# A change to a kernel

A Trainium2 kernel in Tile for eight cores. Each change is traced through the code before it is run; then its result is given, and at the end why.

## The inputs

From the reference program:

~~~python
kernel_name = 'mk_adaln_d1_jaxref_r8_30023c'
~~~

The reference program's inputs, by name, type and shape, before any split over the cores:

~~~text
L0_attn_inputs: bfloat16 [2, 1024, 512]
L0_attn_conv_w: bfloat16 [3, 512, 384]
L0_attn_conv_b: bfloat16 [384]
L0_attn_wq: bfloat16 [128, 16, 64]
L0_attn_bq: bfloat16 [16, 64]
L0_attn_wk: bfloat16 [128, 16, 64]
L0_attn_bk: bfloat16 [16, 64]
L0_attn_wv: bfloat16 [128, 16, 64]
L0_attn_bv: bfloat16 [16, 64]
L0_attn_wo: bfloat16 [16, 64, 128]
L0_attn_bo: bfloat16 [128]
L0_attn_proj_w: bfloat16 [128, 512]
L0_attn_proj_b: bfloat16 [512]
L0_ffn_base_w: bfloat16 [512, 512]
L0_ffn_base_b: bfloat16 [512]
L0_ffn_A: bfloat16 [64, 512]
L0_ffn_B: bfloat16 [16, 512, 64]
L0_ffn_router_w: bfloat16 [16, 512]
L0_c: bfloat16 [2, 512]
L0_wmod: bfloat16 [512, 3072]
~~~

## The kernel

This version passes the check below.

~~~python
import numpy as np
import concourse.bass as bass
from concourse import mybir
BF = mybir.dt.bfloat16
F32 = mybir.dt.float32
OP = mybir.AluOpType
AF = mybir.ActivationFunctionType
AX = mybir.AxisListType
NEG = -1e30
EPS = 1e-5
ALL = ("core_a", "core_b", "hbm")
def input_shard_spec():
    return {
        "L0_wmod": (None, ALL),
        "L0_ffn_B": (ALL, None, None),
        "L0_ffn_base_w": (ALL, None),
    }
def kernel(tc, ins, outs):
    nc = tc.nc
    ins = {k: v[:] for k, v in ins.items()}
    out = outs[0][:].flatten_outer_dims()
    x_d = ins["L0_attn_inputs"].flatten_outer_dims()
    with (
        tc.sbuf_pool(name="w", bufs=1) as wp,
        tc.sbuf_pool(name="a", bufs=2) as ap_,
        tc.psum_pool(name="ps", bufs=1) as pp,
    ):
        def W(name, shape, dt=BF):
            return wp.tile(shape, dt, name=name)
        def PS(tag, shape, dt=F32):
            return pp.tile(shape, dt, name=tag, tag=tag)
        def T(name, shape, dt=BF):
            return ap_.tile(shape, dt, name=name)
        everym = W("everym", [128, 8, 6], F32)
        everw = W("everw", [128, 8, 768])
        every = W("every", [128, 2, 8, 512])
        with tc.collective(
            replica_groups=[list(range(8))], shared_outs=[everym[:], everw[:], every[:]], sems=8
        ) as cc:
            with tc.manual_schedule(engines={mybir.EngineType.PE, mybir.EngineType.SP}):
                build(tc, nc, ins, out, x_d, W, PS, T, everym, everw, every, cc)
def build(tc, nc, ins, out, x_d, W, PS, T, everym, everw, every, cc):
    g = nc.gpsimd
    pe = nc.tensor
    ve = nc.vector
    ac = nc.scalar
    ac.preload_act_table_set("natural_log_exp_and_others")
    c_sb = W("c_sb", [128, 2, 4])
    ac.dma_start(out=c_sb[:], in_=ins["L0_c"].rearrange("b (p k) -> p b k", p=128))
    wm = W("wm", [128, 4, 384])
    wm_d = ins["L0_wmod"].rearrange("(p k) n -> p k n", p=128)
    ac.dma_start(out=wm[:, 0:2], in_=wm_d[:, 0:2])
    batch = ve.partition_id() // 4
    pid = nc.sync.partition_id()
    x_sb = W("x_sb", [128, 2, 512])
    for b in range(2):
        nc.sync.dma_start(out=x_sb[:, b], in_=x_d[bass.ds(pid * 256 + b * 128, 128), :])
    nc.sync.dma_start(out=wm[:, 2:4], in_=wm_d[:, 2:4])
    cw = W("cw", [128, 3, 4, 384])
    cw_d = ins["L0_attn_conv_w"].rearrange("t (k p) n -> p t k n", p=128)
    nc.sync.dma_start(out=cw[:, 1], in_=cw_d[:, 1])
    xh = W("xh", [2, 512])
    nc.sync.dma_start(out=xh[0:1, :], in_=x_d[bass.ds((pid * 256 + 2047) % 2048, 1), :])
    nc.sync.dma_start(out=xh[1:2, :], in_=x_d[bass.ds((pid * 256 + 256) % 2048, 1), :])
    tab = np.ones((8, 2), np.float32)
    tab[[0, 4], 0] = 0.0
    tab[[3, 7], 1] = 0.0
    tab_d = nc.inline_tensor(tab, name="halo_mask")
    hm = W("hm", [128, 2], F32)
    nc.sync.dma_start(out=hm[:], in_=tab_d[bass.ds(pid, 1), :].broadcast_to([128, 2]))
    late_loads = []
    def late(**kw):
        late_loads.append(nc.sync.dma_start(**kw))
    late(out=cw[:, 0], in_=cw_d[:, 0])
    Bm = W("Bm", [128, 4, 2, 64])
    B_d = ins["L0_ffn_B"].rearrange("e (c p) r -> e p c r", p=128)
    for e in range(2):
        late(out=Bm[:, :, e], in_=B_d[e])
    bw = W("bw", [64, 512])
    late(out=bw[:], in_=ins["L0_ffn_base_w"])
    late(out=cw[:, 2], in_=cw_d[:, 2])
    rows = W("rows", [36, 128])
    g.dma_start(out=rows[0:3, :], in_=ins["L0_attn_conv_b"].flatten().rearrange("(c p) -> c p", p=128))
    g.dma_start(out=rows[3:11, :], in_=ins["L0_attn_bq"].rearrange("(c h) e -> c (h e)", h=2))
    g.dma_start(out=rows[11:19, :], in_=ins["L0_attn_bk"].rearrange("(c h) e -> c (h e)", h=2))
    g.dma_start(out=rows[19:27, :], in_=ins["L0_attn_bv"].rearrange("(c h) e -> c (h e)", h=2))
    g.dma_start(out=rows[27:28, :], in_=ins["L0_attn_bo"].flatten().rearrange("(c p) -> c p", p=128))
    g.dma_start(out=rows[28:32, :], in_=ins["L0_ffn_base_b"].flatten().rearrange("(c p) -> c p", p=128))
    g.dma_start(out=rows[32:36, :], in_=ins["L0_attn_proj_b"].flatten().rearrange("(c p) -> c p", p=128))
    a2 = W("a2", [128, 512])
    late(out=a2[0:64, :], in_=ins["L0_ffn_A"])
    late(out=a2[64:128, :], in_=ins["L0_ffn_A"])
    rw = W("rw", [16, 512])
    late(out=rw[:], in_=ins["L0_ffn_router_w"])
    wq = W("wq", [128, 1024])
    wk = W("wk", [128, 1024])
    wv = W("wv", [128, 1024])
    late(out=wq[:], in_=ins["L0_attn_wq"].rearrange("d h e -> d (h e)"))
    late(out=wk[:], in_=ins["L0_attn_wk"].rearrange("d h e -> d (h e)"))
    late(out=wv[:], in_=ins["L0_attn_wv"].rearrange("d h e -> d (h e)"))
    pw = W("pw", [128, 512])
    nc.sync.dma_start(out=pw[:], in_=ins["L0_attn_proj_w"])
    wo = W("wo", [128, 8, 128])
    nc.sync.dma_start(out=wo[:], in_=ins["L0_attn_wo"].rearrange("h e w -> (h e) w").rearrange("(c p) w -> p c w", p=128))
    zero = W("zero", [128, 512])
    ve.memset(zero[:], 0.0)
    def diag(name, val, base=0.0, op=OP.not_equal):
        t = W(name, [128, 128])
        ve.memset(t[:], base)
        g.affine_select(out=t[:], in_=t[:], pattern=[[-1, 128]], compare_op=op, fill=val, base=0, channel_multiplier=1)
        return t
    ident = diag("ident", 1.0)
    nident = diag("nident", -1.0)
    mq = diag("mq", NEG, op=OP.is_ge)
    mk = W("mk", [128, 128])
    ve.memset(mk[:], 0.0)
    g.affine_select(out=mk[:], in_=mk[:], pattern=[[1, 128]], compare_op=OP.is_ge, fill=NEG, base=0, channel_multiplier=-1)
    vaug = W("vaug", [128, 2, 16, 65])
    ve.memset(vaug[:, :, :, 64:65], 1.0)
    epst = W("epst", [128, 1], F32)
    ve.memset(epst[:], EPS)
    def warm(n, cols):
        ps = PS("o", [128, 512])
        for _ in range(n):
            pe.matmul(ps[:, 0:cols], zero[:, 0:128], zero[:, 0:cols], start=True, stop=True)
    warm(9, 512)
    region = tc.manual_schedule(engines={mybir.EngineType.DVE})
    region.__enter__()
    sg = W("sg", [128, 2, 4], F32)
    ac.activation(out=sg[:], in_=c_sb[:], func=AF.Exp, scale=-1.0)
    ve.tensor_scalar(out=sg[:], in0=sg[:], scalar1=1.0, scalar2=None, op0=OP.add)
    ve.reciprocal(out=sg[:], in_=sg[:])
    sc = W("sc", [128, 2, 4])
    ve.tensor_tensor(out=sc[:], in0=sg[:], in1=c_sb[:], op=OP.mult)
    ps = PS("m0", [128, 3, 2])
    for j in range(3):
        for k in range(4):
            pe.matmul(ps[:, j, :], wm[:, k, j * 128:(j + 1) * 128], sc[:, :, k], start=(k == 0), stop=(k == 3))
    mps = ps
    def send_mod():
        msg = W("msg", [128, 6], F32)
        ve.tensor_copy(out=msg[:], in_=mps[:].rearrange("p j b -> p (j b)"))
        inc = cc.remote_dma_broadcast_einops(everym[:], msg[:], remote_sem=cc.sems[0], repeat="R p f -> S p R f")
        cc.wait_inc(cc.sems[0], inc, acquire=[everym[:]])
    def rstd(rs, var, n):
        ac.activation(out=rs, in_=var, func=AF.Ln, bias=epst[0:n])
        ac.activation(out=rs, in_=rs, func=AF.Exp, scale=-0.5)
    def normed(dst, src, mean, rs):
        ve.tensor_scalar(out=dst, in0=src, scalar1=mean, scalar2=rs, op0=OP.subtract, op1=OP.mult)
    warm(4, 256)
    xn = W("xn", [128, 2, 512])
    mvs = []
    for b in range(2):
        st = T("st", [128, 6], F32)
        mv = T("mv", [128, 2], F32)
        rs = T("rs", [128, 1], F32)
        bn = ve.bn_stats(out=st[:], in_=x_sb[:, b, :])
        if b == 1:
            send_mod()
            tc.add_manual_dep(
                late_loads[0].ins, bn.ins.name,
                mybir.DependencyInfo(mybir.DependencyClass.Sync, mybir.DependencyReason.SCHED_ONLY),
                reason="keeps the DMA queues free for the modulation exchange")
        ve.bn_aggr(out=mv[:], in_=st[:])
        rstd(rs[:], mv[:, 1:2], 128)
        mvs.append((mv, rs))
    xT = [PS("s%d" % kk, [128, 2, 256], BF) for kk in range(2)]
    for b in range(2):
        normed(xn[:, b, :], x_sb[:, b, :], mvs[b][0][:, 0:1], mvs[b][1][:])
        for k in range(4):
            pe.transpose(xT[k // 2][:, k % 2, b * 128:(b + 1) * 128], xn[:, b, k * 128:(k + 1) * 128], ident[:])
        if b == 0:
            warm(2, 256)
    th = W("th", [128, 4, 2], F32)
    ev = everym[:].rearrange("p r (j b) -> p (r j) b", b=2)
    modc = W("modc", [128, 6, 4], F32)
    ve.tensor_copy(out=modc[:].rearrange("p v k -> p (v k)"), in_=ev[:, :, bass.ds(batch, 1)].rearrange("p g o -> p (g o)"))
    ve.tensor_scalar(out=modc[:, 1:5:3, :], in0=modc[:, 1:5:3, :], scalar1=1.0, scalar2=None, op0=OP.add)
    hT = W("hT", [128, 4, 258])
    for k in (0, 2, 1, 3):
        dst = hT[:, k, 1:257]
        src = xT[k // 2][:, k % 2, :]
        if k < 2:
            ve.tensor_scalar(out=dst, in0=src, scalar1=modc[:, 1, k:k + 1], scalar2=modc[:, 0, k:k + 1], op0=OP.mult, op1=OP.add)
        else:
            ac.activation(out=dst, in_=src, func=AF.Identity, scale=modc[:, 1, k:k + 1], bias=modc[:, 0, k:k + 1])
    xnh = W("xnh", [2, 512])
    sth = W("sth", [2, 6], F32)
    mvh = W("mvh", [2, 2], F32)
    rsh = W("rsh", [2, 1], F32)
    ve.bn_stats(out=sth[:], in_=xh[:])
    ve.bn_aggr(out=mvh[:], in_=sth[:])
    rstd(rsh[:], mvh[:, 1:2], 2)
    normed(xnh[:], xh[:], mvh[:, 0:1], rsh[:])
    region.__exit__(None, None, None)
    qkv = W("qkv", [128, 3, 256])
    cps = [PS(t, [128, 256]) for t in ("m0", "m1", "o")]
    warm_done = [0]
    def conv(t, gs):
        for gq in gs:
            for k in (0, 2, 1, 3):
                pe.matmul(cps[gq][:], cw[:, t, k, gq * 128:(gq + 1) * 128], hT[:, k, t:t + 256], start=(t == 1 and k == 0), stop=(t == 2 and k == 3))
    def ffn_weights():
        wmsg = W("wmsg", [128, 768])
        tw = PS("t0", [128, 768], BF)
        for c in range(4):
            pe.transpose(tw[:, c * 128:(c + 1) * 128], Bm[:, c].rearrange("p e r -> p (e r)"), ident[:])
        for k in range(4):
            pe.transpose(tw[:, 512 + k * 64:576 + k * 64], bw[:, k * 128:(k + 1) * 128], ident[0:64, 0:64])
        ac.mul(wmsg[:, 0:512], tw[:, 0:512], 0.5)
        ac.copy(out=wmsg[:, 512:768], in_=tw[:, 512:768])
        inc = cc.remote_dma_broadcast_einops(everw[:], wmsg[:], remote_sem=cc.sems[1], repeat="R p f -> S p R f")
        cc.wait_inc(cc.sems[1], inc, acquire=[everw[:]])
    gcol = W("gcol", [128, 4, 4])
    pwg = W("pwg", [128, 512])
    gbb = W("gbb", [128, 512], F32)
    gbias = W("gbias", [128, 512], F32)
    bo2 = W("bo2", [128, 1], F32)
    AT = W("AT", [128, 4, 128])
    RT = W("RT", [128, 4, 16])
    def gate_cols():
        gates = modc[:, 2:6:3, :]
        gs = W("gs", [128, 2, 4], F32)
        ga_ = W("ga_", [128, 2, 4], F32)
        gf = W("gf", [128, 2, 4], F32)
        ve.tensor_scalar(out=gs[:], in0=gates, scalar1=0.0, scalar2=2.0, op0=OP.is_ge, op1=OP.mult)
        ve.scalar_tensor_tensor(out=ga_[:], in0=gs[:], scalar=-1.0, in1=gates, op0=OP.add, op1=OP.mult)
        ve.tensor_scalar(out=ga_[:], in0=ga_[:], scalar1=0.25, scalar2=None, op0=OP.max)
        ve.scalar_tensor_tensor(out=gf[:], in0=gs[:], scalar=-1.0, in1=ga_[:], op0=OP.add, op1=OP.mult)
        ve.tensor_copy(out=gcol[:, 0:2], in_=gf[:])
        ve.tensor_tensor(out=gcol[:, 2], in0=gf[:, 1], in1=cols[:, 28:32], op=OP.mult)
        ve.tensor_tensor(out=gcol[:, 3], in0=gf[:, 0], in1=cols[:, 32:36], op=OP.mult)
    def gate_rows(i, tag="m1"):
        ps = PS(tag, [128, 512])
        for k in range(4):
            pe.matmul(ps[:, k * 128:(k + 1) * 128], gcol[:, i, k:k + 1].broadcast_to([128, 128]), ident[:], start=True, stop=True)
        return ps
    def prep_proj():
        ps = gate_rows(0, "t0")
        gab = W("gab", [128, 512])
        ac.copy(out=gab[:], in_=ps[:])
        g.tensor_tensor(out=pwg[:], in0=pw[:], in1=gab[:], op=OP.mult)
    def prep_gb():
        ps = gate_rows(1, "s0")
        ac.copy(out=gbb[:], in_=ps[:])
        ps = gate_rows(2, "s1")
        ve.tensor_copy(out=gbias[:], in_=ps[:])
    def prep_bo():
        ps = PS("m1", [128, 1])
        for c in range(8):
            pe.matmul(ps[:], wo[:, c, :], colb[:, 19 + c:20 + c], start=(c == 0), stop=(c == 7))
        ve.tensor_tensor(out=bo2[:], in0=ps[:], in1=cols[:, 27:28], op=OP.add)
    def prep_router():
        tp = PS("t1", [128, 4, 144], BF)
        for k in range(4):
            pe.transpose(tp[:, k, 0:128], a2[:, k * 128:(k + 1) * 128], ident[:])
        for k in range(4):
            pe.transpose(tp[:, k, 128:144], rw[:, k * 128:(k + 1) * 128], ident[0:16, 0:16])
        ac.copy(out=AT[:], in_=tp[:, :, 0:128])
        ac.copy(out=RT[:], in_=tp[:, :, 128:144])
    conv(1, (0, 1))
    tph = PS("t0", [128, 4, 2], BF)
    for k in range(4):
        pe.transpose(tph[:, k, :], xnh[:, k * 128:(k + 1) * 128], ident[0:2, 0:2])
    tpb = PS("t1", [128, 36], BF)
    pe.transpose(tpb[:], rows[:], ident[0:36, 0:36])
    conv(1, (2,))
    ve.tensor_tensor(out=th[:], in0=tph[:], in1=modc[:, 1].unsqueeze(2).broadcast_to([128, 4, 2]), op=OP.mult)
    ve.tensor_tensor(out=th[:], in0=th[:], in1=modc[:, 0].unsqueeze(2).broadcast_to([128, 4, 2]), op=OP.add)
    ve.tensor_tensor(out=hT[:, :, 0:258:257], in0=th[:], in1=hm[:, 0:2].unsqueeze(1).broadcast_to([128, 4, 2]), op=OP.mult)
    cols = W("cols", [128, 36], F32)
    ve.tensor_copy(out=cols[:], in_=tpb[:])
    colb = W("colb", [128, 36])
    ve.tensor_copy(out=colb[:], in_=cols[:])
    conv(0, range(3))
    ffn_weights()
    gate_cols()
    prep_gb()
    prep_proj()
    conv(2, range(3))
    ac.activation(out=qkv[:, 0, :], in_=cps[0][:], func=AF.Identity, bias=cols[:, 0:1])
    ve.tensor_scalar(out=qkv[:, 1, :], in0=cps[1][:], scalar1=cols[:, 1:2], scalar2=None, op0=OP.add)
    ac.activation(out=qkv[:, 2, :], in_=cps[2][:], func=AF.Identity, bias=cols[:, 2:3])
    prep_router()
    qh = W("qh", [128, 8, 256])
    kh = W("kh", [128, 8, 256])
    hb = [0]
    def head_pair(dst, w, src, bias0, j, on_act):
        tag = ("s0", "s1", "t0", "t1", "m0", "m1")[hb[0] % 6]
        hb[0] += 1
        ps = PS(tag, [128, 2, 256])
        for i in range(2):
            c = 2 * j + i
            pe.matmul(ps[:, i, :], w[:, c * 128:(c + 1) * 128], qkv[:, src, :], start=True, stop=True)
        if on_act:
            for i in range(2):
                c = 2 * j + i
                ac.activation(out=dst[:, c, :], in_=ps[:, i, :], func=AF.Identity, bias=cols[:, bias0 + c:bias0 + c + 1])
        else:
            ve.tensor_tensor(
                out=dst[:, 2 * j:2 * j + 2, :], in0=ps[:],
                in1=cols[:, bias0 + 2 * j:bias0 + 2 * j + 2].unsqueeze(2).broadcast_to([128, 2, 256]), op=OP.add)
    def v_heads(b):
        ps = PS("o", [128, 2, 512])
        for hf in range(2):
            pe.matmul(ps[:, hf, :], qkv[:, 2, b * 128:(b + 1) * 128], wv[:, hf * 512:(hf + 1) * 512], start=True, stop=True)
        for hf in range(2):
            ac.copy(out=vaug[:, b, hf * 8:(hf + 1) * 8, 0:64], in_=ps[:, hf].rearrange("p (h e) -> p h e", e=64))
    OT = W("OT", [128, 2, 8, 128])
    units = [(b, hf) for b in range(2) for hf in range(2)]
    sps, tps, ms, pbs, ops = {}, {}, {}, {}, {}
    def tokens(u):
        b, hf = units[u]
        return slice(b * 128, (b + 1) * 128), hf
    def mask_s(u):
        sps[u] = [PS("s%d" % par, [128, 4, 128]) for par in range(2)]
        for par in range(2):
            pe.matmul(sps[u][par][:], ident[:], mq[:].unsqueeze(1).broadcast_to([128, 4, 128]), start=True, stop=False, skip_group_check=True)
    def qk_s(u):
        tb, hf = tokens(u)
        for i in range(4):
            for par in range(2):
                r = slice(par * 64, par * 64 + 64)
                pe.matmul(sps[u][par][:, i, :], qh[r, 4 * hf + i, tb], kh[r, 4 * hf + i, tb], start=False, stop=True, skip_group_check=True)
        ms[u] = [T("m%d" % par, [128, 4]) for par in range(2)]
        for par in range(2):
            ve.tensor_reduce(out=ms[u][par][:], in_=sps[u][par][:], op=OP.max, axis=AX.X)
    def qk_t(u):
        tb, hf = tokens(u)
        tps[u] = [PS("t%d" % par, [128, 4, 128]) for par in range(2)]
        for i in range(4):
            for par in range(2):
                r = slice(par * 64, par * 64 + 64)
                pe.matmul(tps[u][par][:, i, :], kh[r, 4 * hf + i, tb], qh[r, 4 * hf + i, tb], start=(i == 0), stop=False, skip_group_check=True)
        if u == 3:
            for par in range(2):
                pe.matmul(tps[u][par][:], ident[:], mk[:].unsqueeze(1).broadcast_to([128, 4, 128]), start=False, stop=False, skip_group_check=True)
    def sub_max(u):
        pbs[u] = [T("p%d" % par, [128, 4, 128]) for par in range(2)]
        for par in range(2):
            t, p = tps[u][par], pbs[u][par]
            for i in range(4):
                pe.matmul(t[:, i, :], ms[u][par][:, i:i + 1].broadcast_to([128, 128]), nident[:], start=False, stop=True, skip_group_check=True)
            ac.activation(out=p[:], in_=t[:], func=AF.Exp, scale=0.125)
            if u == 3:
                continue
            g.affine_select(out=p[:], in_=p[:], pattern=[[0, 4], [1, 128]], compare_op=OP.is_ge, fill=0.0, base=0, channel_multiplier=-1)
    def pv(u):
        b, hf = units[u]
        o = PS("o", [128, 2, 512])
        ov = o[:, :, 0:260].rearrange("p a (i e) -> p a i e", e=65)
        for par in range(2):
            for i in range(4):
                pe.matmul(ov[:, par, i, :], pbs[u][par][:, i, :], vaug[:, b, 8 * hf + 2 * i + par, :], start=True, stop=True)
        rc = T("rc", [128, 2, 4, 1], F32)
        ve.reciprocal(out=rc[:], in_=ov[:, :, :, 64:65])
        o_sb = T("o_sb", [128, 4, 2, 64])
        ve.tensor_tensor(out=o_sb[:].rearrange("p i a e -> p a i e"), in0=ov[:, :, :, 0:64], in1=rc[:].broadcast_to([128, 2, 4, 64]), op=OP.mult)
        ops[u] = o_sb
    def o_t(u):
        b, hf = units[u]
        tp = PS("m0", [128, 4, 128], BF)
        for i in range(4):
            pe.transpose(tp[:, i, :], ops[u][:, i].rearrange("p a e -> p (a e)"), ident[:])
        ac.copy(out=OT[:, b, 4 * hf:4 * hf + 4, :], in_=tp[:])
    out_sb = [[W("out_sb%d%d" % (b, n), [128, 256]) for n in range(2)] for b in range(2)]
    F = [dict(), dict()]
    def f_x(b):
        x1 = F[b]["x1"] = PS("s%d" % b, [128, 512])
        pe.matmul(x1[:], ident[:], x_sb[:, b, :], start=True, stop=False, skip_group_check=True)
        for k in range(4):
            pe.matmul(x1[:, k * 128:(k + 1) * 128], gcol[:, 3, k:k + 1].broadcast_to([128, 128]), ident[:], start=False, stop=False, skip_group_check=True)
    def f_wo(b):
        ps = PS("m1", [128, 128])
        for c in range(8):
            pe.matmul(ps[:], wo[:, c, :], OT[:, b, c, :], start=(c == 0), stop=(c == 7))
        oT = F[b]["oT"] = T("oT", [128, 128])
        ac.activation(out=oT[:], in_=ps[:], func=AF.Identity, bias=bo2[:])
    def f_x1(b):
        x1 = F[b]["x1"]
        pe.matmul(x1[:], F[b]["oT"][:], pwg[:], start=False, stop=True, skip_group_check=True)
        st = T("st2", [128, 6], F32)
        ve.bn_stats(out=st[:], in_=x1[:])
        mv2 = T("mv2", [128, 2], F32)
        ve.bn_aggr(out=mv2[:], in_=st[:])
        rs = T("rs2", [128, 1], F32)
        rstd(rs[:], mv2[:, 1:2], 128)
        xn2 = F[b]["xn2"] = T("xn2", [128, 512])
        normed(xn2[:], x1[:], mv2[:, 0:1], rs[:])
        x1s = F[b]["x1s"] = T("x1s", [128, 512], F32)
        ac.copy(out=x1s[:], in_=x1[:])
        g.tensor_tensor(out=x1s[:], in0=x1s[:], in1=gbias[:], op=OP.add)
    def f_h2(b):
        tp = [PS("t%d" % kk, [128, 2, 128], BF) for kk in range(2)]
        for k in range(4):
            pe.transpose(tp[k // 2][:, k % 2, :], F[b]["xn2"][:, k * 128:(k + 1) * 128], ident[:])
        h2 = F[b]["h2"] = T("h2", [128, 4, 128])
        for k in range(4):
            src = tp[k // 2][:, k % 2, :]
            if k < 2:
                ve.tensor_scalar(out=h2[:, k, :], in0=src, scalar1=modc[:, 4, k:k + 1], scalar2=modc[:, 3, k:k + 1], op0=OP.mult, op1=OP.add)
            else:
                ac.activation(out=h2[:, k, :], in_=src, func=AF.Identity, scale=modc[:, 4, k:k + 1], bias=modc[:, 3, k:k + 1])
    def f_router(b):
        h2 = F[b]["h2"]
        lg = PS(("m0", "t0")[b], [128, 16])
        for k in range(4):
            pe.matmul(lg[:], h2[:, k, :], RT[:, k, :], start=(k == 0), stop=(k == 3))
        rp = PS(("m1", "t1")[b], [128, 128])
        for k in range(4):
            pe.matmul(rp[:], AT[:, k, :], h2[:, k, :], start=(k == 0), stop=(k == 3))
        resT = F[b]["resT"] = T("resT", [128, 128])
        ac.copy(out=resT[:], in_=rp[:])
        top = T("top", [128, 8], F32)
        ve.max(out=top[:], in_=lg[:])
        ngm = T("ngm", [128, 1], F32)
        ve.tensor_scalar(out=ngm[:], in0=top[:, 0:1], scalar1=-1.0, scalar2=None, op0=OP.mult)
        ex = T("ex", [128, 16], F32)
        ac.activation(out=ex[:], in_=lg[:], func=AF.Exp, bias=ngm[:])
        k1 = T("k1", [128, 16], F32)
        ve.tensor_scalar(out=k1[:], in0=lg[:], scalar1=top[:, 1:2], scalar2=None, op0=OP.is_ge)
        kp = T("kp", [128, 16], F32)
        ve.tensor_scalar(out=kp[:], in0=k1[:], scalar1=1e-6, scalar2=None, op0=OP.add)
        dn = T("dn", [128, 1], F32)
        we = T("we", [128, 16], F32)
        ve.scalar_tensor_tensor(out=we[:], in0=ex[:], scalar=1.0, in1=kp[:], op0=OP.mult, op1=OP.mult, accum_out=dn[:])
        ve.reciprocal(out=dn[:], in_=dn[:])
        cmb = F[b]["cmb"] = T("cmb", [128, 16])
        ve.scalar_tensor_tensor(out=cmb[:], in0=ex[:], scalar=dn[:], in1=k1[:], op0=OP.mult, op1=OP.mult)
    def f_base(b):
        if b == 0:
            o = PS("o", [128, 2, 512])
            F[b]["y"] = [o[:, n, 0:256] for n in range(2)]
        else:
            F[b]["y"] = [PS("s%d" % n, [128, 256])[:] for n in range(2)]
        for n in range(2):
            for k in range(4):
                pe.matmul(F[b]["y"][n], F[b]["h2"][:, k, :], everw[:, 4 * n:4 * n + 4, 512 + k * 64:576 + k * 64], start=(k == 0), stop=False)
    def f_gate(b):
        G = F[b]["G"] = [T("G%d" % hf, [128, 4, 128]) for hf in range(2)]
        rb = F[b]["resT"][:].unsqueeze(1).broadcast_to([128, 4, 128])
        for hf in range(2):
            cp = PS("m%d" % hf, [128, 4, 128])
            for jj in range(4):
                for i in range(2):
                    e = 8 * hf + 2 * jj + i
                    pe.matmul(cp[64 * i:64 * i + 64, jj, :], F[b]["cmb"][:, e:e + 1].broadcast_to([128, 64]), ident[:], start=True, stop=True)
            if hf == 0:
                for q in range(2):
                    ve.tensor_tensor(out=G[hf][:, 2 * q:2 * q + 2], in0=cp[:, 2 * q:2 * q + 2], in1=rb[:, 2 * q:2 * q + 2], op=OP.mult)
            else:
                cs = T("cs", [128, 4, 128])
                ac.copy(out=cs[:], in_=cp[:])
                ve.tensor_tensor(out=G[hf][:], in0=cs[:], in1=rb, op=OP.mult)
    def f_y(b, n):
        y = F[b]["y"][n]
        cs = slice(n * 256, (n + 1) * 256)
        for j in range(8):
            pe.matmul(y, F[b]["G"][j // 4][:, j % 4, :], everw[:, j, cs], start=False, stop=(j == 7))
        yg = T("yg", [128, 256], F32)
        ve.tensor_tensor(out=yg[:], in0=y, in1=gbb[:, cs], op=OP.mult)
        ve.tensor_tensor(out=out_sb[b][n][:], in0=yg[:], in1=F[b]["x1s"][:, cs], op=OP.add)
    for j in range(2):
        head_pair(qh, wq, 0, 3, j, j == 1)
    for j in range(2):
        head_pair(kh, wk, 1, 11, j, j == 1)
    mask_s(0)
    qk_s(0)
    for j in range(2, 4):
        head_pair(qh, wq, 0, 3, j, True)
    for j in range(2, 4):
        head_pair(kh, wk, 1, 11, j, j == 3)
    v_heads(0)
    mask_s(1)
    qk_s(1)
    qk_t(0)
    sub_max(0)
    v_heads(1)
    mask_s(2)
    qk_s(2)
    qk_t(1)
    sub_max(1)
    pv(0)
    mask_s(3)
    qk_s(3)
    qk_t(2)
    sub_max(2)
    pv(1)
    o_t(0)
    prep_bo()
    f_x(0)
    qk_t(3)
    sub_max(3)
    o_t(1)
    pv(2)
    f_wo(0)
    f_x(1)
    o_t(2)
    pv(3)
    f_x1(0)
    o_t(3)
    f_wo(1)
    f_h2(0)
    f_x1(1)
    f_router(0)
    f_base(0)
    f_h2(1)
    f_gate(0)
    f_router(1)
    f_y(0, 0)
    f_y(0, 1)
    f_gate(1)
    f_base(1)
    f_y(1, 0)
    f_y(1, 1)
    pieces = []
    for b in range(2):
        parts = b + 1
        for n in range(2):
            for q in range(parts):
                pieces.append((b, slice(n * 256, (n + 1) * 256), n, slice(q * (128 // parts), (q + 1) * (128 // parts)), cc.sems[2 + len(pieces)]))
    for arm in tc.SwitchCoreId([mybir.EngineType.Pool], n=128):
        if arm.logical % 8 != 0:
            for b, cs, n, pr, sem in pieces:
                cc.remote_dma_broadcast_einops(every[pr, b, :, cs], out_sb[b][n][pr, :], remote_sem=sem, repeat="R p f -> S p R f")
    outv = out.rearrange("(r b p) d -> b p r d", r=8, b=2)
    for b, cs, n, pr, sem in pieces:
        cc.wait_inc(sem, 14, acquire=[every[pr, b, :, cs]])
        if pr.start == 0:
            nc.scalar.dma_start(out=out[b * 128:(b + 1) * 128, cs], in_=out_sb[b][n][:])
        nc.sync.dma_start(out=outv[b][pr, 1:8, cs], in_=every[pr, b, 1:8, cs])
~~~

## The check

Each version is built for the chip and then run in the instruction-level simulator with its race detector on. The run must end, and the outputs must be finite and agree with the reference within bounds. A version can fail by a data race, a semaphore race, a deadlock, NaN or inf, wrong values, a read of memory that it has not written, or a refusal by the build. The simulator fills memory that was never written with NaN and refuses most reads of bytes that still belong to an earlier tile. Tile gives a tile its slot at its first write; tiles of one tag take their slots in the order in which the code first writes them, while other ready work may be reordered; a deadlock over slots is found when the kernel is built.

## Change 1, to the kernel above

~~~diff
--- before.py
+++ after.py
@@ -50,7 +50,6 @@
     wm = W("wm", [128, 4, 384])
     wm_d = ins["L0_wmod"].rearrange("(p k) n -> p k n", p=128)
     ac.dma_start(out=wm[:, 0:2], in_=wm_d[:, 0:2])
-    batch = ve.partition_id() // 4
     pid = nc.sync.partition_id()
     x_sb = W("x_sb", [128, 2, 512])
     for b in range(2):
@@ -126,6 +125,7 @@
     warm(9, 512)
     region = tc.manual_schedule(engines={mybir.EngineType.DVE})
     region.__enter__()
+    batch = ve.partition_id() // 4
     sg = W("sg", [128, 2, 4], F32)
     ac.activation(out=sg[:], in_=c_sb[:], func=AF.Exp, scale=-1.0)
     ve.tensor_scalar(out=sg[:], in0=sg[:], scalar1=1.0, scalar2=None, op0=OP.add)
@@ -193,8 +193,9 @@
     rstd(rsh[:], mvh[:, 1:2], 2)
     normed(xnh[:], xh[:], mvh[:, 0:1], rsh[:])
     region.__exit__(None, None, None)
+    warm(8, 256)
     qkv = W("qkv", [128, 3, 256])
-    cps = [PS(t, [128, 256]) for t in ("m0", "m1", "o")]
+    cps = [PS(t, [128, 256]) for t in ("m0", "m1", "s0")]
     warm_done = [0]
     def conv(t, gs):
         for gq in gs:
@@ -241,7 +242,7 @@
         ac.copy(out=gab[:], in_=ps[:])
         g.tensor_tensor(out=pwg[:], in0=pw[:], in1=gab[:], op=OP.mult)
     def prep_gb():
-        ps = gate_rows(1, "s0")
+        ps = gate_rows(1, "o")
         ac.copy(out=gbb[:], in_=ps[:])
         ps = gate_rows(2, "s1")
         ve.tensor_copy(out=gbias[:], in_=ps[:])
@@ -258,13 +259,14 @@
             pe.transpose(tp[:, k, 128:144], rw[:, k * 128:(k + 1) * 128], ident[0:16, 0:16])
         ac.copy(out=AT[:], in_=tp[:, :, 0:128])
         ac.copy(out=RT[:], in_=tp[:, :, 128:144])
-    conv(1, (0, 1))
+    conv(1, (0, 1, 2))
+    warm(6, 256)
     tph = PS("t0", [128, 4, 2], BF)
     for k in range(4):
         pe.transpose(tph[:, k, :], xnh[:, k * 128:(k + 1) * 128], ident[0:2, 0:2])
     tpb = PS("t1", [128, 36], BF)
     pe.transpose(tpb[:], rows[:], ident[0:36, 0:36])
-    conv(1, (2,))
+    warm(3, 256)
     ve.tensor_tensor(out=th[:], in0=tph[:], in1=modc[:, 1].unsqueeze(2).broadcast_to([128, 4, 2]), op=OP.mult)
     ve.tensor_tensor(out=th[:], in0=th[:], in1=modc[:, 0].unsqueeze(2).broadcast_to([128, 4, 2]), op=OP.add)
     ve.tensor_tensor(out=hT[:, :, 0:258:257], in0=th[:], in1=hm[:, 0:2].unsqueeze(1).broadcast_to([128, 4, 2]), op=OP.mult)
@@ -519,13 +521,14 @@
         for n in range(2):
             for q in range(parts):
                 pieces.append((b, slice(n * 256, (n + 1) * 256), n, slice(q * (128 // parts), (q + 1) * (128 // parts)), cc.sems[2 + len(pieces)]))
-    for arm in tc.SwitchCoreId([mybir.EngineType.Pool], n=128):
+    outv = out.rearrange("(r b p) d -> b p r d", r=8, b=2)
+    for arm in tc.SwitchCoreId([mybir.EngineType.Pool, mybir.EngineType.SP], n=128):
         if arm.logical % 8 != 0:
             for b, cs, n, pr, sem in pieces:
                 cc.remote_dma_broadcast_einops(every[pr, b, :, cs], out_sb[b][n][pr, :], remote_sem=sem, repeat="R p f -> S p R f")
-    outv = out.rearrange("(r b p) d -> b p r d", r=8, b=2)
-    for b, cs, n, pr, sem in pieces:
-        cc.wait_inc(sem, 14, acquire=[every[pr, b, :, cs]])
-        if pr.start == 0:
-            nc.scalar.dma_start(out=out[b * 128:(b + 1) * 128, cs], in_=out_sb[b][n][:])
-        nc.sync.dma_start(out=outv[b][pr, 1:8, cs], in_=every[pr, b, 1:8, cs])
+        else:
+            for b, cs, n, pr, sem in pieces:
+                if pr.start == 0:
+                    nc.sync.dma_start(out=out[b * 128:(b + 1) * 128, cs], in_=out_sb[b][n][:])
+                cc.wait_inc(sem, 14, acquire=[every[pr, b, :, cs]])
+                nc.sync.dma_start(out=outv[b][pr, 1:8, cs], in_=every[pr, b, 1:8, cs])
~~~

### Trace

1. The diff, hunk by hunk.
   - `batch = ve.partition_id() // 4` moves to just after `region.__enter__()`.
   - `warm(8, 256)` is added after `region.__exit__`: a new tile of tag "o", never read.
   - The third tile of `cps` changes tag from "o" to "s0".
   - `prep_gb` takes `gate_rows(1, "o")` instead of "s0".
   - `conv(1, ...)` runs its three groups in one call, followed by `warm(6, 256)`. `warm(3, 256)` stands where `conv(1, (2,))` was.
   - `outv` is built before the switch. The switch covers Pool and SP. Waits and stores move into its `else` arm, and the own-row store changes from `nc.scalar` to `nc.sync`.

2. `batch`: does every reader come after the new line? The only reader is `ev[:, :, bass.ds(batch, 1)]` in the `modc` copy, a `ve` instruction later in the same DVE region. The register belongs to the engine that uses it, and the division by 4 still gives 0 for cores 0-3 and 1 for cores 4-7.

3. PSUM total. The tags are m0, m1, s0, s1, t0, t1 at one 2 KiB bank each. "o" is two banks because of `PS("o", [128, 2, 512])`. That is 8 banks, the number the Trainium skill gives on its PSUM page. `cps[2]` is 256 × 4 = 1024 bytes, inside the s0 bank, and `gate_rows` is 2048 bytes, inside "o".

4. Slot order on "s0". Earlier tile: `xT[0]`, BF [128, 2, 256], 1024 bytes. It is written by the transposes and read by the two `ve.tensor_scalar` writes of `hT` for k = 0 and 1. Next tile: `cps[2]`, first written by `conv(1, (0, 1, 2))` at gq = 2, k = 0.
   - Could the wait for `xT[0]` close a cycle? Those reads need only `modc` and the transposes, all earlier in the code. `cps[2]` itself reads `hT[:, 0, 1:257]`, which those reads produce. No cycle forms.
   - After it, `head_pair` with `hb[0] = 0` takes s0. Its matmul reads `qkv[:, 0]`, and its slot waits for `ac.activation(out=qkv[:, 2, :], in_=cps[2][:]...)`. That needs `conv(2, range(3))`, already earlier on PE. The chain runs forward only.

5. Slot order on "o". The order is warm(9), warm(4), warm(2), warm(8), warm(6), warm(3), gate_rows(1), `v_heads(0)`. The warm tiles have only PE writers, so each releases when its matmuls end. gate_rows(1) is read by `ac.copy(out=gbb[:], in_=ps[:])`, which depends on nothing later. With PE in manual order, the first writes follow the printed order. Had `cps[2]` stayed on "o", the added warm(6) would have waited on a tile still accumulating. The move to s0 removes that.

6. Do other users of s0 overlap the live `cps[2]`? Between conv(1) and conv(2) the code opens the warm tiles (o), tph (t0), tpb (t1), tw (t0), gate_rows on o, s1 and t0. None takes s0, m0 or m1. "s1" held `xT[1]`, read by the two `ac.activation` writes of `hT`, before gate_rows(2).

7. Accumulation flags. For each gq, `start` fires at t = 1, k = 0, the first in order (0, 2, 1, 3), and `stop` at t = 2, k = 3. The Trainium skill says a first matmul clears the written bits of the whole bank on the quadrants it writes. Three groups are open at once, in m0, m1 and s0, three different banks. The warm matmuls use `start=True` in the "o" banks only, so they clear none of those bits.

8. Halo. conv(1) reads columns 1..256 of `hT`; the edges 0 and 257 are written by the `tensor_tensor` into `hT[:, :, 0:258:257]`. conv(0) reads 0..255 and comes after that write in the code; conv(2) reads 2..257. All columns have writers.

9. Final switch, sends. Pieces: b = 0 gives two with 128 rows, b = 1 gives four with 64 rows, six in all on `cc.sems[2]` to `cc.sems[7]`; sems = 8 suffices. Ranks 1..7 send each piece. Seven senders at 2 each give the 14 that `wait_inc` names, as the unchanged constant requires.

10. Core 0 in the `else` arm. First trip: store `out_sb[0][0]` into rows 0-127, wait sem 2 for 14, store slots 1..7. The third trip (b = 1, rows 0-63) stores all 128 own rows, since `out_sb[1][0]` is whole. The fourth (rows 64-127) skips that store. The sixth waits sem 7. Own rows go to r = 0 and remote rows to `outv[b][pr, 1:8, cs]`, so the destinations are disjoint and cover all rows. SP may issue these DMAs, and bf16 to bf16 needs no cast.
    - Could core 0 block its own senders? It sends nothing here, and its earlier broadcasts precede the switch. Ranks 1..7 do not wait for core 0's stores.

11. Cores 1..7. They no longer wait on sems 2..7, and no longer write `out`. Was their `out` ever right? The passing code stored each core's own `out_sb` at rows 0-255 on every core, which is right only on rank 0, so the comparison must rest on core 0.
    - The repeat `"R p f -> S p R f"` is the one used for `everym`, which every core needs, so ranks 1..7 probably still receive these writes and increments. Does an unwaited increment race? No printed line on those cores waits on, clears or reuses sems 2..7, and no printed line reads or rewrites `every` there. What the end of the collective does with its semaphores is left out.

12. The waits inside the arm. `cc.wait_inc` is traced in arms 0, 8, 16 and so on. Which engine carries the wait, and whether counts accumulate across arms, is not printed. Arm 0, the first traced, would still ask for 14. Both Pool and SP are in the switch list.

13. Weighing. The PSUM retagging closes by the order in steps 4 and 5. The riskiest new access is core 0's read of `every[pr, b, 1:8, cs]`, closed by `cc.wait_inc(sem, 14, acquire=[every[pr, b, :, cs]])` just above it in the same arm. The leading doubt is the unconsumed increments on cores 1..7, which would surface as a semaphore race if something unseen clears them. On the printed lines the forecast is a pass, with moderate confidence.

Verdict before the run: it passes the check (chance of passing: 57 in 100).

### Result

The version failed with a semaphore race.

~~~text
concourse.bass_interp.WorkerRaceCondition: Worker process crashed during simulation: 3 (exit code 1), 4 (exit code 1), 5 (exit code 1), 6 (exit code 1), 7 (exit code 1), 8 (exit code 1)
Worker 3 raised bass_rust.SemaphoreRace: SP (I-5169) waits for semaphore $103 collective_2_88 >= 14, which counts Pool (I-2620) (incremented it to 16), but core 2 (I-1013), which incremented it to 2, is not ordered after it: on hardware it may land before the wait and be what the wait sees instead.
(The other workers' errors are in this exception's `raised`, and on stderr.)
~~~

## Trying a fix

On worker 3, SP waits for $103 >= 14; the local Pool instruction I-2620 brought it to 16, and core 2's I-1013 had brought it to 2. The difference fits a pad of 14: the change moved `cc.wait_inc(sem, 14, ...)` into the `else` arm, so only arms with `arm.logical % 8 == 0` announce it. The join raises each sender arm by 14 on its own semaphore. All seven senders still add 2 each there, so the wait can be met by the pad alone, and nothing orders these remote increments after it. $103 is likely one of `cc.sems[2]` to `cc.sems[7]`. Every arm has to announce the same 14, so that the real increments are what is awaited. Core 0's stores need their announcement inside their arm; the sender arms therefore get theirs after their sends, for all six pieces.

~~~diff
--- before.py
+++ after.py
@@ -527,4 +527,6 @@
             for b, cs, n, pr, sem in pieces:
                 cc.remote_dma_broadcast_einops(every[pr, b, :, cs], out_sb[b][n][pr, :], remote_sem=sem, repeat="R p f -> S p R f")
+            for b, cs, n, pr, sem in pieces:
+                cc.wait_inc(sem, 14, acquire=[every[pr, b, :, cs]])
         else:
             for b, cs, n, pr, sem in pieces:
~~~

With 14 announced in both kinds of arm, the join has nothing to pad. Each core receives 7 × 2 = 14 on each of the six semaphores, and the final wait counts all of them. The declarations come after all sends and hold no engine, so no send should wait for its peers. The remaining risk is how the join merges equal totals, or a fault in core 0's arm that the first failure hid. A pass is likely. Chance of passing: 82 in 100.

The patched version passed the check.

The pass bears out the unequal totals: with 14 declared in the sender arms too, the race is gone. It does not show by itself that I-2620 was the pad, which stays an inference from the sum, and the patched version was not run on a chip. The patch cures the fault. Given up is the sender arms' freedom from a declaration of their own; the single store arm and the new tags stay.

## Why change 1 failed

The deciding rule comes from the tools' source: `cc.wait_inc` only declares a count, arms may declare different totals, and the join pads the others up to the largest. Every announced count is waited for at kernel end. The passing kernel was protected because its declarations stood after the switch, at the same 14 on every core.

No printed line reads `every` on a sender core.

The trace in hindsight. Step 11 went wrong at "They no longer wait on sems 2..7", and its answer "No printed line on those cores waits on, clears or reuses sems 2..7" rests on that. It assumed that removing the declaration removes the wait. The other arm's 14 still binds these cores at the join and at kernel end. Comparing the totals per arm shows it: 14 in one arm, none in the other, while every core receives 14.

Step 12 asked whether counts accumulate across the receiving arms and left the unequal pair, a sending arm against arm 0, unexamined. Its question about which engine carries the wait was misplaced, since `wait_inc` executes nothing by default. For the same reason step 10's "wait sem 2 for 14" is really a hold on the later SP read of `every`.

Step 13 named the right symptom, "unconsumed increments on cores 1..7", but tied it to an unseen clear and forecast a pass. The PSUM recounts in steps 3 to 7 stand, and the patched version leaves that part of the change as it was.

To carry over. When a `cc.wait_inc` moves into one arm of a core switch, compare the count each arm announces on that semaphore with the increments that core really receives. An arm that declares less is padded locally, and if its core really receives more than the arm declares, those remote pushes then race with the pad at the final wait.
